# A change to a kernel

A Trainium2 kernel in Tile for eight cores. Each change is traced through the code before it is run; then its result is given, and at the end why.

## The inputs

From the reference program:

~~~python
kernel_name = 'mk_adj_preln_d1_adj_r2_a94aad'
_drawn_inputs = setup_float32
def setup_float32(seed: int=0):
    np.random.seed(seed)
    _w = jnp.asarray
    def _rec_inputs():
        import jax
        import jax.numpy as jnp
        _gk = jax.random.key(0)
        x = 7.22e-05 + 1 * jax.random.normal(jax.random.fold_in(_gk, 1), (8, 1024, 512), jnp.float32)
        _a = jax.random.bernoulli(jax.random.fold_in(_gk, 2), 0.015625, (8, 1024, 1024))
        _a = jnp.logical_or(_a, jnp.swapaxes(_a, -1, -2))
        _a = jnp.logical_or(_a, jnp.eye(1024, dtype=bool))
        _af = _a.astype(jnp.float32)
        _af = _af * jax.random.uniform(jax.random.fold_in(_gk, 3), (8, 1024, 1024), jnp.float32, 0.05, 4.42607)
        adj = _af
        return (x, adj)
    x, adj = _rec_inputs()
    def _L0_gnn_setup():
        import jax, jax.numpy as jnp
        import numpy as np
        NUM_HEADS = 16
        key = jax.random.key(0)
        ks = jax.random.split(key, 7)
        B, N, D = (16, 256, 512)
        return {'x': jax.random.normal(ks[0], (B, N, D), dtype=jnp.float32), 'spatial_encoding': jax.random.normal(ks[1], (B, N, N), dtype=jnp.float32), 'edge_encoding': jax.random.normal(ks[2], (B, N, N), dtype=jnp.float32), 'Wq': jax.random.normal(ks[3], (D, D), dtype=jnp.float32) * D ** (-0.5), 'Wk': jax.random.normal(ks[4], (D, D), dtype=jnp.float32) * D ** (-0.5), 'Wv': jax.random.normal(ks[5], (D, D), dtype=jnp.float32) * D ** (-0.5), 'Wo': jax.random.normal(ks[6], (D, D), dtype=jnp.float32) * D ** (-0.5)}
    _L0_gnn_all = _L0_gnn_setup()
    _L0_gnn_in = {k: v for k, v in _L0_gnn_all.items() if k in ('Wq', 'Wk', 'Wv', 'Wo')}
    del _L0_gnn_all
    return {'x': x, 'adj': adj, 'L0_gnn_Wq': _L0_gnn_in['Wq'], 'L0_gnn_Wk': _L0_gnn_in['Wk'], 'L0_gnn_Wv': _L0_gnn_in['Wv'], 'L0_gnn_Wo': _L0_gnn_in['Wo']}
def setup_float32(seed=0):
    import zlib
    import numpy as np
    out = dict(_drawn_inputs(seed))
    spreads = {}
    factors = {'L0_gnn_Wq': 3.331, 'L0_gnn_Wk': 3.282}
    for name, (base, spread) in spreads.items():
        noise = np.random.default_rng([zlib.crc32(name.encode()), seed]).standard_normal(out[name].shape)
        drawn = base * np.exp(spread * noise) if base else spread * noise
        out[name] = jnp.asarray(drawn.astype(out[name].dtype))
    for name, factor in factors.items():
        out[name] = (out[name] * factor).astype(out[name].dtype)
    return out
def setup_inputs():
    return {k: jnp.asarray(v).astype(jnp.bfloat16) for k, v in setup_float32(0).items()}
~~~

## The kernel

This version passes the check below.

~~~python
from concourse import mybir
import concourse.bass as bass
import concourse.masks as masks
BF = mybir.dt.bfloat16
F32 = mybir.dt.float32
ACTF = mybir.ActivationFunctionType
ALU = mybir.AluOpType
ET_ = mybir.EngineType
N, D, H, HD = 1024, 512, 16, 32
NT = N // 128
KT = D // 128
HG = 4
CH = 256
NCH = N // CH
SCALE = D ** -0.5
EPS = 1e-5
LAG = 5
FIRST_AV = 10
TAIL = 12
OPEN_AT = 50
def input_shard_spec():
    ax = ("core_a", "core_b", "hbm")
    return {"x": (ax, None, None), "adj": (ax, None, None)}
def kernel(tc, ins, outs):
    nc = tc.nc
    x, adj = ins["x"], ins["adj"]
    out = outs[0]
    with (
        tc.sbuf_pool(name="const", bufs=1) as cp,
        tc.sbuf_pool(name="work", bufs=2) as wp,
        tc.sbuf_pool(name="pp", bufs=12) as pp,
        tc.psum_pool(name="ps_s", bufs=2) as ps_s,
        tc.psum_pool(name="ps_a", bufs=1) as ps_a,
        tc.psum_pool(name="ps_m", bufs=1) as ps_m,
    ):
        xs = cp.tile([128, NT, D], BF, name="xs")
        xr = x[0].rearrange("(t p) d -> p t d", p=128)
        wall = cp.tile([128, 4, KT, D], BF, name="wall")
        wraw = {nm: wall[:, i] for i, nm in enumerate(("Wk", "Wq", "Wv", "Wo"))}
        wr = {nm: ins["L0_gnn_" + nm][:, :].rearrange("(t p) d -> p t d", p=128) for nm in wraw}
        adjs = cp.tile([128, NT, N], BF, name="adjs")
        ar = adj[0].rearrange("(t p) m -> p t m", p=128)
        for i in range(2):
            nc.sync.dma_start(out=xs[:, 2 * i:2 * i + 2, :], in_=xr[:, 2 * i:2 * i + 2, :])
        for nm in ("Wk", "Wq"):
            nc.sync.dma_start(out=wraw[nm][:, 0, :], in_=wr[nm][:, 0, :])
        nc.sync.dma_start(out=xs[:, 4:8, :], in_=xr[:, 4:8, :])
        nc.sync.dma_start(out=wraw["Wv"], in_=wr["Wv"])
        nc.sync.dma_start(out=adjs[:, 0:2, :], in_=ar[:, 0:2, :])
        nc.sync.dma_start(out=adjs[:, 2:4, :], in_=ar[:, 2:4, :])
        for nm in ("Wk", "Wq"):
            nc.sync.dma_start(out=wraw[nm][:, 1:4, :], in_=wr[nm][:, 1:4, :])
        for c in (2, 3):
            nc.sync.dma_start(out=adjs[:, 2 * c:2 * c + 2, :], in_=ar[:, 2 * c:2 * c + 2, :])
        nc.sync.dma_start(out=wraw["Wo"], in_=wr["Wo"])
        warm = cp.tile([128, 512], BF, name="warm")
        nc.gpsimd.memset(warm[:], 0.0)
        ident = cp.tile([128, 128], BF, name="ident")
        masks.make_identity(nc, ident[:])
        Vx = [cp.tile([128, H, HD + 1], BF, name=f"V{t}") for t in range(NT)]
        for t in range(NT):
            nc.gpsimd.memset(Vx[t][:, :, HD:HD + 1], 1.0)
        hT = [[cp.tile([128, 2, 512], BF, name=f"hT{h}{k}") for k in range(2)] for h in range(2)]
        hn = [cp.tile([128, D], BF, name=f"hn{t}") for t in range(NT)]
        wkq = [cp.tile([128, 2, KT, 128], BF, name=f"wkq{g}") for g in range(HG)]
        wT = {nm: cp.tile([128, KT, D], BF, name="T" + nm) for nm in ("Wv", "Wo")}
        qT = [cp.tile([128, N], BF, name=f"qT{g}") for g in range(HG)]
        kT = [cp.tile([128, N], BF, name=f"kT{g}") for g in range(HG)]
        ET = [cp.tile([128, NT, CH], BF, name=f"ET{c}") for c in range(NCH)]
        with tc.manual_schedule(engines={ET_.PE, ET_.Activation, ET_.DVE, ET_.Pool, ET_.SP}):
            def dummy(n, pool=None, name="misc"):
                p = (pool or ps_m).tile([128, 512], F32, name=name)
                for i in range(n):
                    nc.tensor.matmul(p[:], warm[:, 0:128], warm[:], start=True, stop=True, skip_group_check=True)
            sts = [cp.tile([128, 4, 6], F32, name=f"st{hf}") for hf in range(2)]
            def bn(t):
                nc.vector.bn_stats(sts[t // 4][:, t % 4, :], xs[:, t, :])
            def ln_stats(hf):
                ts = range(hf * 4, hf * 4 + 4)
                st = sts[hf]
                mv = wp.tile([128, 4, 2], F32, name="mv")
                for j, t in enumerate(ts):
                    nc.vector.bn_aggr(mv[:, j, :], st[:, j, :])
                ve = wp.tile([128, 4], F32, name="ve")
                nc.vector.tensor_scalar(ve[:], mv[:, :, 1], EPS, None, op0=ALU.add)
                sd = wp.tile([128, 4], F32, name="sd")
                nc.scalar.activation(sd[:], ve[:], ACTF.Sqrt)
                rs = wp.tile([128, 4], F32, name="rs")
                nc.vector.reciprocal(rs[:], sd[:])
                return mv, rs
            def ln_norm(hf, mv, rs, on_act, on_pool):
                nb = wp.tile([128, 4], F32, name="nb")
                nc.vector.scalar_tensor_tensor(nb[:], mv[:, :, 0], -1.0, rs[:], op0=ALU.mult, op1=ALU.mult)
                for j in range(4):
                    t = hf * 4 + j
                    if j in on_act:
                        nc.scalar.activation(hn[t][:], xs[:, t, :], ACTF.Identity, bias=nb[:, j:j + 1],
                                             scale=rs[:, j:j + 1])
                    else:
                        eng = nc.gpsimd if j in on_pool else nc.vector
                        eng.tensor_scalar(hn[t][:], xs[:, t, :], rs[:, j:j + 1], nb[:, j:j + 1],
                                          op0=ALU.mult, op1=ALU.add)
            def trans_h(hf, evac1):
                ps = [ps_m.tile([128, 2, 512], BF, name="misc"), ps_a.tile([128, 2, 512], BF, name="po")]
                for j in range(4):
                    for kt in range(KT):
                        nc.tensor.transpose(ps[kt // 2][:, kt % 2, j * 128:(j + 1) * 128],
                                            hn[hf * 4 + j][:, kt * 128:(kt + 1) * 128], ident[:])
                nc.vector.tensor_scalar(hT[hf][0][:], ps[0][:], 0.0, None, op0=ALU.max)
                evac1(hT[hf][1][:], ps[1][:])
            def relu_act(o, i):
                nc.scalar.activation(o, i, ACTF.Relu)
            def relu_dve(o, i):
                nc.vector.tensor_scalar(o, i, 0.0, None, op0=ALU.max)
            bank = {"pool": (ps_m, "misc")}
            done = {(0, 0, 0), (1, 0, 0)}
            def bank_tile(shape, dt):
                pool, name = bank["pool"]
                return pool.tile(shape, dt, name=name)
            def job_kq(g, copy=nc.vector.tensor_copy):
                p = {}
                def step(i):
                    if i == 0:
                        p[0] = bank_tile([128, 2, KT, 128], BF)
                    nm = ("Wk", "Wq")[i]
                    for kt in range(KT):
                        nc.tensor.transpose(p[0][:, i, kt, :], wraw[nm][:, g, kt * 128:(kt + 1) * 128], ident[:])
                    if i == 1:
                        copy(wkq[g][:], p[0][:])
                return [lambda i=i: step(i) for i in range(2)]
            def job_trans(nm, kh, copy=nc.vector.tensor_copy):
                p = {}
                def step(k2):
                    if k2 == 0:
                        p[0] = bank_tile([128, 2, 512], BF)
                    kt = kh * 2 + k2
                    for ot in range(KT):
                        nc.tensor.transpose(p[0][:, k2, ot * 128:(ot + 1) * 128],
                                            wraw[nm][:, ot, kt * 128:(kt + 1) * 128], ident[:])
                    if k2 == 1:
                        copy(wT[nm][:, kh * 2:kh * 2 + 2, :], p[0][:])
                return [lambda i=i: step(i) for i in range(2)]
            def job_proj(which, g, hf):
                p = {}
                dst = (kT, qT)[which]
                def step(kt):
                    if kt == 0:
                        p[0] = bank_tile([128, 512], F32)
                    nc.tensor.matmul(p[0][:], wkq[g][:, which, kt, :], hT[hf][kt // 2][:, kt % 2, :],
                                     start=kt == 0, stop=kt == KT - 1)
                    if kt == KT - 1:
                        nc.vector.tensor_copy(dst[g][:, hf * 512:(hf + 1) * 512], p[0][:])
                        done.add((which, g, hf))
                return [lambda i=i: step(i) for i in range(KT)]
            def job_v(t):
                p = {}
                def step(kt):
                    if kt == 0:
                        p[0] = bank_tile([128, H, HD], F32)
                    nc.tensor.matmul(p[0][:], hT[t // 4][kt // 2][:, kt % 2, (t % 4) * 128:(t % 4 + 1) * 128],
                                     wT["Wv"][:, kt, :], start=kt == 0, stop=kt == KT - 1)
                    if kt == KT - 1:
                        nc.vector.tensor_copy(Vx[t][:, :, 0:HD], p[0][:])
                        done.add(("v", t))
                return [lambda i=i: step(i) for i in range(KT)]
            def make_E(c):
                p = ps_s.tile([128, NT, CH], BF, name="s")
                for mt in range(NT):
                    for j in range(2):
                        nc.tensor.transpose(p[:, mt, j * 128:(j + 1) * 128],
                                            adjs[:, 2 * c + j, mt * 128:(mt + 1) * 128], ident[:])
                nc.scalar.activation(ET[c][:], p[:], ACTF.Exp, scale=2.0)
            def run(job):
                for s in job:
                    s()
            bank["pool"] = (ps_s, "s")
            dummy(8)
            for t in range(4):
                bn(t)
            mv0, rs0 = ln_stats(0)
            run(job_kq(0, copy=nc.scalar.copy))
            ln_norm(0, mv0, rs0, (2,), (3,))
            bn(4)
            bn(5)
            dummy(3, ps_s, "s")
            trans_h(0, relu_act)
            run(job_trans("Wv", 0, nc.scalar.copy))
            bn(6)
            bn(7)
            pk = ps_m.tile([128, 512], F32, name="misc")
            pq = ps_a.tile([128, 512], F32, name="po")
            for w, p in ((0, pk), (1, pq)):
                for kt in range(KT):
                    nc.tensor.matmul(p[:], wkq[0][:, w, kt, :], hT[0][kt // 2][:, kt % 2, :],
                                     start=kt == 0, stop=kt == KT - 1)
            mv1, rs1 = ln_stats(1)
            nc.scalar.copy(qT[0][:, 0:512], pq[:])
            nc.vector.tensor_copy(kT[0][:, 0:512], pk[:])
            ln_norm(1, mv1, rs1, (), (3,))
            BLK = [(0, 256), (256, 256), (512, 256), (768, 256), (768, 128), (896, 128)]
            phases = ([(c, 0) for c in range(NCH)] + [(c, g) for g in range(1, HG) for c in (0, 1)]
                      + [(c, g) for c in (2, 4, 5) for g in range(1, HG)])
            tiles = [(c, g, tp, h) for c, g in phases for tp in range(NT * BLK[c][1] // 512) for h in range(4)]
            units = [tiles[i:i + 3] for i in range(0, len(tiles), 3)]
            NU = len(units)
            fill = []
            fill.append([2, job_proj(0, 0, 1)])
            fill += [[4, job_trans("Wv", 1)]]
            for t, d in zip(range(NT), (8, 9, 9, 10, 11, 12, 12, 13)):
                fill.append([d, job_v(t)])
                if t == 4:
                    fill.append([10, job_proj(1, 0, 1)])
            for g in range(1, HG):
                d = 20 + 10 * (g - 1)
                fill += [[d, job_kq(g)], [d, job_proj(0, g, 0)], [d, job_proj(1, g, 0)], [d, job_proj(0, g, 1)]]
            fill += [[46, job_trans("Wo", 0)], [46, job_trans("Wo", 1)]]
            for g in range(1, HG):
                fill.append([47 + 5 * g, job_proj(1, g, 1)])
            E_AT = {1: 0, 5: 1, 10: 2, 15: 3}
            state = {"P": {}, "po": None, "oT": {}, "frac": 0.0}
            def geom(c, tp):
                n0, w = BLK[c]
                nk = 512 // w
                return n0, w, [tp * nk + k for k in range(nk)]
            def do_S(u):
                needed = {k for c, g, tp, h in units[u] for m in geom(c, tp)[2]
                          for k in ((0, g, m // 4), (1, g, BLK[c][0] // 512))}
                while not needed <= done:
                    one_step(u, True)
                ps = ps_s.tile([128, 3, 512], F32, name="s")
                n = len(units[u])
                for k in range(4):
                    for j, (c, g, tp, h) in enumerate(units[u]):
                        n0, w, mts = geom(c, tp)
                        if k >= len(mts):
                            continue
                        mt = mts[k]
                        nc.tensor.matmul(ps[:, j, k * w:(k + 1) * w],
                                         kT[g][h * 32:(h + 1) * 32, mt * 128:(mt + 1) * 128],
                                         qT[g][h * 32:(h + 1) * 32, n0:n0 + w],
                                         start=k == 0, stop=k == len(mts) - 1, skip_group_check=True)
                P = pp.tile([128, 3, 512], BF, name="P")
                nc.scalar.activation(P[:, 0:n], ps[:, 0:n], ACTF.Exp, scale=SCALE)
                state["P"][u] = P
            def do_mult(u):
                P = state["P"][u]
                eng = nc.gpsimd if (u % 4 == 3 and u < NU - TAIL) else nc.vector
                j = 0
                while j < len(units[u]):
                    c, g, tp, h = units[u][j]
                    e = j
                    while e < len(units[u]) and units[u][e][:3] == (c, g, tp):
                        e += 1
                    n0, w, mts = geom(c, tp)
                    eb = ET[n0 // CH][:, mts[0]:mts[-1] + 1, n0 % CH:n0 % CH + w]
                    Pv = P[:, j:e].rearrange("p j (k n) -> p j k n", n=w)
                    if e - j > 1:
                        eng.tensor_tensor(Pv, Pv, eb.unsqueeze(1).to_broadcast([128, e - j, len(mts), w]),
                                          op=ALU.mult)
                    else:
                        eng.tensor_tensor(Pv[:, 0], Pv[:, 0], eb, op=ALU.mult)
                    j = e
            av = [(u, j) for u in range(NU) for j in range(len(units[u]))]
            def do_AV(it):
                left = 4
                while av and left and max(av[0][0] + (LAG if av[0][0] < NU - TAIL else 2), FIRST_AV) <= it:
                    u, j = av[0]
                    c, g, tp, h = units[u][j]
                    n0, w, mts = geom(c, tp)
                    if not {("v", m) for m in mts} <= done:
                        break
                    av.pop(0)
                    left -= 1
                    P = state["P"][u]
                    if tp == 0 and h == 0:
                        state["po"] = ps_a.tile([128, w // 128, 4, HD + 1], F32, name="po")
                    po = state["po"]
                    for k, mt in enumerate(mts):
                        for nt in range(w // 128):
                            nc.tensor.matmul(po[:, nt, h, :], P[:, j, k * w + nt * 128:k * w + nt * 128 + 128],
                                             Vx[mt][:, g * 4 + h, :],
                                             start=(mt == 0 and h == 0 and nt == 0),
                                             stop=(mt == NT - 1 and h == 3 and nt == w // 128 - 1),
                                             skip_group_check=True)
                    if mts[-1] == NT - 1 and h == 3:
                        end_phase(c, g)
                        break
            def end_phase(c, g):
                print("DBG end", c, g, state["it"], "fill", len(fill), [(j[0], len(j[1])) for j in fill[:6]])
                po = state["po"]
                ntn = BLK[c][1] // 128
                rec = wp.tile([128, ntn, 4], F32, name=f"rec{ntn}")
                nc.vector.reciprocal(rec[:], po[:, :, :, HD])
                on = wp.tile([128, ntn, 4, HD], BF, name=f"on{ntn}")
                nc.vector.tensor_tensor(on[:], po[:, :, :, 0:HD],
                                        rec[:].unsqueeze(3).to_broadcast([128, ntn, 4, HD]), op=ALU.mult)
                add_job(1, 1, [lambda: phase_T(c, g, on)])
            later = []
            def add_job(wait, slack, job):
                later.append((state["it"] + wait, [state["it"] + wait + slack, job]))
            def release(it, force=False):
                for item in list(later):
                    if item[0] <= it or force:
                        later.remove(item)
                        at = 1 if fill and len(fill[0]) == 3 else 0
                        while at < len(fill) and fill[at][0] <= item[1][0]:
                            at += 1
                        fill.insert(at, item[1])
            oTt = [cp.tile([128, HG, 128], BF, name=f"oT{t}") for t in range(NT)]
            def phase_T(c, g, on):
                n0, w = BLK[c]
                ntn = w // 128
                p = bank_tile([128, ntn, 128], BF)
                for nt in range(ntn):
                    nc.tensor.transpose(p[:, nt, :], on[:, nt].rearrange("p h d -> p (h d)"), ident[:])
                for nt in range(ntn):
                    nc.vector.tensor_copy(oTt[n0 // 128 + nt][:, g, :], p[:, nt, :])
                if g == HG - 1 and c < len(BLK) - 1:
                    y = wp.tile([128, ntn, D], BF, name=f"y{ntn}")
                    for nt in range(ntn):
                        add_job(1, 2 + nt, job_out(c, nt, ntn, y))
            def job_out(c, nt, ntn, y):
                p = {}
                t = BLK[c][0] // 128 + nt
                def step(g):
                    if g == 0:
                        p[0] = bank_tile([128, 512], F32)
                    nc.tensor.matmul(p[0][:], oTt[t][:, g, :], wT["Wo"][:, g, :], start=g == 0, stop=g == HG - 1)
                    if g == HG - 1:
                        nc.vector.tensor_tensor(y[:, nt, :], p[0][:], xs[:, t, :], op=ALU.add)
                        if nt == ntn - 1:
                            sends.append((state["it"] + 1, c, y))
                return [lambda i=i: step(i) for i in range(HG)]
            def last_out(gs):
                t = NT - 1
                if gs[0] == 0:
                    state["fin"] = ps_s.tile([128, 512], F32, name="s")
                    nc.tensor.matmul(state["fin"][:], ident[:], xs[:, t, :], start=True, stop=False)
                for g in gs:
                    nc.tensor.matmul(state["fin"][:], oTt[t][:, g, :], wT["Wo"][:, g, :], start=False,
                                     stop=g == HG - 1)
                if gs[-1] == HG - 1:
                    y = wp.tile([128, 1, D], BF, name="y1")
                    nc.scalar.copy(y[:, 0, :], state["fin"][:])
                    exchange(len(BLK) - 1, y)
            sends = []
            land2 = cp.tile([128, 8, 2, D], BF, name="land2")
            adjv = adjs[:].rearrange("p t (h d) -> p t h d", h=2)
            wallv = wall[:].rearrange("p w (a t) d -> p (w a) t d", t=2)
            wallo = wall[:].rearrange("p w (a t) d -> p (w a) t d", t=1)
            slots_of = {0: adjv, 1: wallv, 2: land2[:], 4: wallo[:, 0:8], 5: wallo[:, 8:16]}
            outs_of = {0: adjs[:], 1: wall[:], 2: land2[:], 4: wall[:, 0:2], 5: wall[:, 2:4]}
            sem_of = {0: 0, 1: 1, 2: 2, 4: 0, 5: 1}
            state["cc"] = None
            def open_cc(blocks):
                if state["cc"]:
                    state["cc"].__exit__(None, None, None)
                state["cc"] = tc.collective(replica_groups=[list(range(8))],
                                            shared_outs=[outs_of[c] for c in blocks], sems=len(blocks))
                state["h"] = state["cc"].__enter__()
            def exchange(c, y):
                print("DBG exch", c, state["it"], NU)
                n0, w = BLK[c]
                cc = state["h"]
                recv = cc.sems[sem_of[c]]
                slots = slots_of[c]
                inc = cc.remote_dma_broadcast_einops(slots, y[:], remote_sem=recv, repeat="R p t d -> S p R t d")
                cc.wait_inc(recv, inc, acquire=[outs_of[c]])
                for r in range(8):
                    nc.sync.dma_start(out=out[r, n0:n0 + w].rearrange("(t p) d -> p t d", p=128), in_=slots[:, r])
                if c == 2:
                    open_cc((4, 5))
            banks = [(ps_m, "misc"), (ps_a, "po")]
            ended = {"misc": -1, "po": -1}
            def pick_bank(it):
                for b in banks[:2 if it < FIRST_AV - 1 else 1]:
                    if ended[b[1]] < it:
                        return b
                return None
            def one_step(it, force=False):
                job = fill[0]
                if len(job) == 2:
                    b = pick_bank(it) or (banks[0] if force else None)
                    if b is None:
                        return False
                    bank["pool"] = b
                    job.append(b[1])
                s = job[1].pop(0)
                if not job[1]:
                    fill.pop(0)
                    ended[job[2]] = it
                s()
                return True
            def run_fill(it):
                need, total = 0.0, 0
                for job in fill:
                    total += len(job[1])
                    need = max(need, total / max(1, job[0] - it))
                state["frac"] = min(state["frac"] + need, 4 if it < 12 else 2 if need < 2.3 else 3)
                while state["frac"] >= 1 and fill:
                    if not one_step(it):
                        break
                    state["frac"] -= 1
                if not fill:
                    state["frac"] = 0.0
            it = 0
            while it < NU or av or fill or later:
                state["it"] = it
                if it < NU:
                    do_S(it)
                if it == 1:
                    trans_h(1, relu_dve)
                if it in E_AT:
                    make_E(E_AT[it])
                do_AV(it)
                if it == NU:
                    last_out([0, 1])
                if it == OPEN_AT:
                    open_cc((0, 1, 2))
                if 0 < it <= NU:
                    release(it)
                    run_fill(it)
                elif it:
                    release(it, True)
                    while fill:
                        one_step(it, True)
                        release(it, True)
                for item in list(sends):
                    if item[0] <= it or it >= NU:
                        sends.remove(item)
                        exchange(*item[1:])
                if 0 < it <= NU:
                    do_mult(it - 1)
                it += 1
            last_out([2, 3])
            state["cc"].__exit__(None, None, None)
~~~

## The check

Each version is built for the chip and then run in the instruction-level simulator with its race detector on. The run must end, and the outputs must be finite and agree with the reference within bounds. A version can fail by a data race, a semaphore race, a deadlock, NaN or inf, wrong values, a read of memory that it has not written, or a refusal by the build. The simulator fills memory that was never written with NaN and refuses most reads of bytes that still belong to an earlier tile. Tile gives a tile its slot at its first write; tiles of one tag take their slots in the order in which the code first writes them, while other ready work may be reordered; a deadlock over slots is found when the kernel is built. The race detector takes semaphore waits and drains, with what follows from them, as order. Queue order serves between TensorE's matmuls and transposes, except in the row-tile case below; on another engine it does not order a compute instruction's write after an earlier compute instruction's read, whatever the distance. It also counts as data races, when nothing orders them, two engines on one PSUM bank and 32-partition quadrant, reads included; two matmuls from different row tiles of one tiling mode into one bank and quadrant; and two Pool instructions in which different Q7 cores both read or both write the same 16 partitions, the cores being counted from each operand's start partition. A wait on an engine's compute instruction covers its earlier compute instructions. Most reads of SBUF or PSUM bytes last written under another tensor's name are refused, padding included.

## Change 1, to the kernel above

~~~diff
--- before.py
+++ after.py
@@ -15,9 +15,9 @@
 SCALE = D ** -0.5
 EPS = 1e-5
 LAG = 5
-FIRST_AV = 10
+FIRST_AV = 7
 TAIL = 12
-OPEN_AT = 50
+OPEN_AT = 44
 def input_shard_spec():
     ax = ("core_a", "core_b", "hbm")
     return {"x": (ax, None, None), "adj": (ax, None, None)}
@@ -28,7 +28,7 @@
     with (
         tc.sbuf_pool(name="const", bufs=1) as cp,
         tc.sbuf_pool(name="work", bufs=2) as wp,
-        tc.sbuf_pool(name="pp", bufs=12) as pp,
+        tc.sbuf_pool(name="pp", bufs=9) as pp,
         tc.psum_pool(name="ps_s", bufs=2) as ps_s,
         tc.psum_pool(name="ps_a", bufs=1) as ps_a,
         tc.psum_pool(name="ps_m", bufs=1) as ps_m,
@@ -57,9 +57,10 @@
         nc.gpsimd.memset(warm[:], 0.0)
         ident = cp.tile([128, 128], BF, name="ident")
         masks.make_identity(nc, ident[:])
-        Vx = [cp.tile([128, H, HD + 1], BF, name=f"V{t}") for t in range(NT)]
-        for t in range(NT):
-            nc.gpsimd.memset(Vx[t][:, :, HD:HD + 1], 1.0)
+        Vx = [[cp.tile([128, 4, 4, HD + 1], BF, name=f"V{g}{q}") for q in range(2)] for g in range(HG)]
+        for g in range(HG):
+            for q in range(2):
+                nc.gpsimd.memset(Vx[g][q][:, :, :, HD:HD + 1], 1.0)
         hT = [[cp.tile([128, 2, 512], BF, name=f"hT{h}{k}") for k in range(2)] for h in range(2)]
         hn = [cp.tile([128, D], BF, name=f"hn{t}") for t in range(NT)]
         wkq = [cp.tile([128, 2, KT, 128], BF, name=f"wkq{g}") for g in range(HG)]
@@ -139,6 +140,7 @@
                                             wraw[nm][:, ot, kt * 128:(kt + 1) * 128], ident[:])
                     if k2 == 1:
                         copy(wT[nm][:, kh * 2:kh * 2 + 2, :], p[0][:])
+                        done.add((nm, kh))
                 return [lambda i=i: step(i) for i in range(2)]
             def job_proj(which, g, hf):
                 p = {}
@@ -152,17 +154,20 @@
                         nc.vector.tensor_copy(dst[g][:, hf * 512:(hf + 1) * 512], p[0][:])
                         done.add((which, g, hf))
                 return [lambda i=i: step(i) for i in range(KT)]
-            def job_v(t):
+            def job_v(g, q):
                 p = {}
-                def step(kt):
-                    if kt == 0:
-                        p[0] = bank_tile([128, H, HD], F32)
-                    nc.tensor.matmul(p[0][:], hT[t // 4][kt // 2][:, kt % 2, (t % 4) * 128:(t % 4 + 1) * 128],
-                                     wT["Wv"][:, kt, :], start=kt == 0, stop=kt == KT - 1)
-                    if kt == KT - 1:
-                        nc.vector.tensor_copy(Vx[t][:, :, 0:HD], p[0][:])
-                        done.add(("v", t))
-                return [lambda i=i: step(i) for i in range(KT)]
+                def step(j):
+                    if j == 0:
+                        p[0] = bank_tile([128, 4, 4, HD], F32)
+                    for kt in range(KT):
+                        nc.tensor.matmul(p[0][:, j], hT[q][kt // 2][:, kt % 2, j * 128:(j + 1) * 128],
+                                         wT["Wv"][:, kt, g * 128:(g + 1) * 128],
+                                         start=j == 0 and kt == 0, stop=j == 3 and kt == KT - 1,
+                                         skip_group_check=True)
+                    if j == 3:
+                        nc.vector.tensor_copy(Vx[g][q][:, :, :, 0:HD], p[0][:])
+                        done.add(("v", g, q))
+                return [lambda i=i: step(i) for i in range(4)]
             def make_E(c):
                 p = ps_s.tile([128, NT, CH], BF, name="s")
                 for mt in range(NT):
@@ -198,25 +203,20 @@
             nc.vector.tensor_copy(kT[0][:, 0:512], pk[:])
             ln_norm(1, mv1, rs1, (), (3,))
             BLK = [(0, 256), (256, 256), (512, 256), (768, 256), (768, 128), (896, 128)]
-            phases = ([(c, 0) for c in range(NCH)] + [(c, g) for g in range(1, HG) for c in (0, 1)]
-                      + [(c, g) for c in (2, 4, 5) for g in range(1, HG)])
+            phases = ([(c, 0) for c in (0, 1, 2)] + [(c, g) for g in range(1, HG) for c in (0, 1)]
+                      + [(2, g) for g in range(1, HG)] + [(c, g) for c in (4, 5) for g in range(HG)])
             tiles = [(c, g, tp, h) for c, g in phases for tp in range(NT * BLK[c][1] // 512) for h in range(4)]
             units = [tiles[i:i + 3] for i in range(0, len(tiles), 3)]
             NU = len(units)
-            fill = []
-            fill.append([2, job_proj(0, 0, 1)])
-            fill += [[4, job_trans("Wv", 1)]]
-            for t, d in zip(range(NT), (8, 9, 9, 10, 11, 12, 12, 13)):
-                fill.append([d, job_v(t)])
-                if t == 4:
-                    fill.append([10, job_proj(1, 0, 1)])
-            for g in range(1, HG):
-                d = 20 + 10 * (g - 1)
-                fill += [[d, job_kq(g)], [d, job_proj(0, g, 0)], [d, job_proj(1, g, 0)], [d, job_proj(0, g, 1)]]
-            fill += [[46, job_trans("Wo", 0)], [46, job_trans("Wo", 1)]]
-            for g in range(1, HG):
-                fill.append([47 + 5 * g, job_proj(1, g, 1)])
-            E_AT = {1: 0, 5: 1, 10: 2, 15: 3}
+            fill = [[2, job_proj(0, 0, 1)], [5, job_trans("Wv", 1)], [6, job_v(0, 0)], [8, job_v(0, 1)],
+                    [10, job_proj(1, 0, 1)]]
+            for g, d in ((1, 15), (2, 26), (3, 36)):
+                fill += [[d, job_kq(g)], [d, job_proj(0, g, 0)], [d, job_proj(1, g, 0)], [d, job_proj(0, g, 1)],
+                         [d + 3, job_v(g, 0)], [d + 5, job_v(g, 1)]]
+            fill += [[42, job_trans("Wo", 0)], [42, job_trans("Wo", 1)]]
+            for g, d in ((1, 47), (2, 52), (3, 57)):
+                fill.append([d, job_proj(1, g, 1)])
+            E_AT = {1: 0, 5: 1, 10: 2, 20: 3}
             state = {"P": {}, "po": None, "oT": {}, "frac": 0.0}
             def geom(c, tp):
                 n0, w = BLK[c]
@@ -267,7 +267,7 @@
                     u, j = av[0]
                     c, g, tp, h = units[u][j]
                     n0, w, mts = geom(c, tp)
-                    if not {("v", m) for m in mts} <= done:
+                    if not {("v", g, m // 4) for m in mts} <= done:
                         break
                     av.pop(0)
                     left -= 1
@@ -278,7 +278,7 @@
                     for k, mt in enumerate(mts):
                         for nt in range(w // 128):
                             nc.tensor.matmul(po[:, nt, h, :], P[:, j, k * w + nt * 128:k * w + nt * 128 + 128],
-                                             Vx[mt][:, g * 4 + h, :],
+                                             Vx[g][mt // 4][:, mt % 4, h, :],
                                              start=(mt == 0 and h == 0 and nt == 0),
                                              stop=(mt == NT - 1 and h == 3 and nt == w // 128 - 1),
                                              skip_group_check=True)
@@ -415,7 +415,7 @@
                 do_AV(it)
                 if it == NU:
                     last_out([0, 1])
-                if it == OPEN_AT:
+                if it >= OPEN_AT and not state["cc"] and {("Wo", 0), ("Wo", 1)} <= done:
                     open_cc((0, 1, 2))
                 if 0 < it <= NU:
                     release(it)
~~~

### Trace

1. Hunks in order.
 - `FIRST_AV` 10 to 7 and `OPEN_AT` 50 to 44: first AV matmul, last use of the `po` bank by fill jobs, opening of the collective.
 - `pp` goes from 12 slots to 9 (tag `P`).
 - `Vx` becomes `Vx[g][q]`, shape [128, 4, 4, 33]; the memsets of the ones column follow.
 - `job_trans` adds `(nm, kh)` to `done`.
 - `job_v(g, q)` uses one PSUM bank for four key tiles of one head group.
 - `phases` drops (3, 0) and adds (4, 0) and (5, 0); fill deadlines change; `E_AT` moves chunk 3 from 15 to 20.
 - `do_AV` tests `("v", g, m // 4)` and reads `Vx[g][mt // 4][:, mt % 4, h, :]`.
 - `open_cc` opens once both Wo transposes are issued.

2. Counts. Phases: (0,0), (1,0), (2,0), six of blocks 0 and 1, three of (2,g), all of 16 tiles, then eight of 8 tiles. 12·16 + 8·8 = 256 tiles, hence 86 units as before, the last with one tile. Blocks 0, 1, 2, 4, 5 cover rows 0 to 1023 with all four groups each. `oTt[6][:, 0]` and `oTt[7][:, 0]`, once written by (3,0), now come from (4,0) and (5,0). ET[3] serves both through `n0 // CH` = 3 and `n0 % CH` = 0 or 128.

3. `job_v` in PSUM: [128, 4, 4, 32] fp32 is 2048 bytes, one bank. Does a single `start` suffice for four column ranges? Only j=0, kt=0 has it. The Trainium skill's PSUM page says `first_mm` clears the bits of the whole bank on the quadrants written, and later matmuls overwrite where the bit is clear. So kt=0 of j=1 overwrites columns 128 to 255 and kt=1..3 add; j=3 likewise. All 128 partitions are written each time, so no quadrant stays stale. Each j has its own columns and only the first matmul has `start`, so no group clears another.

4. `job_v` indices: `hT[q][kt // 2][:, kt % 2, j*128:...]` is key tile 4q+j; `wT["Wv"][:, kt, g*128:...]` is heads 4g to 4g+3. AV reads mt//4, mt%4, h: the same mapping. Columns 0:32 come from DVE, column 32 from the Pool memsets, issued earlier. The copy has three free dimensions at most and goes PSUM to SBUF on DVE, which is legal. V's total bytes do not change, and `pp` shrinks.

5. Can a fill job hold `po` when AV opens its tile at it=7? That would place the job's remaining matmuls behind a matmul waiting for them. Run by hand; need is the largest total over remaining trips, mostly set by deadline 15:
 - it=1: need 4, four steps of proj(0,0,1) on misc.
 - it=2: 28/13, both steps of Wv half 1 on misc.
 - it=3 and 4: two steps each, v(0,0) done at 4.
 - it=5: v(0,1) starts; misc ended at 4, below 5, so misc is picked first.
 - it=6: v(0,1) done; the next job finds misc ended at 6 and only one bank offered, so it stops.
 No fill job ever takes `po` there. The last `po` user before AV is `trans_h(1)` at it=1, evacuated by `relu_dve`.

6. First AV: it=7 tiles 0–3, it=8 tiles 4–7 (v(0,0)), it=9 tiles 8–11 (v(0,1), done at 6), it=10 tiles 12–15 and end of (0,0). By it=12 it has caught up with the lag of 5.

7. Nine P slots: exp(u+9) waits for AV(u). A cycle needs AV(u) to stand on PE behind S(u+11), which waits for exp(u+9) through the two `ps_s` slots. AV(0) is issued at it=7, against a limit of 10. With lag 5, the slack is five trips. Can a late V job use that up? From it=6 only misc serves, and a finished job blocks a new start in the same trip, so a four-step job takes about two trips.
 - Group 1: projections end near 15, v(1,0) near 18, v(1,1) near 21; their AV starts at 21 and 23.
 - Group 2: `do_S(26)` forces the first projections; v(2,0) near 30, v(2,1) near 34; due 31 and 34.
 - Group 3: `do_S(37)` and `do_S(40)` force the projections; v(3,0) near 42, v(3,1) near 45; due 42 and 45.
 A slip of one or two trips stays within five, and AV moves four tiles against three.

8. Q and K before use: (2,0) starts at unit 10, and proj(1,0,1) finishes at 8. (0,1), (0,2), (0,3), (2,1) start at units 16, 26, 37, 48; `while not needed <= done: one_step(u, True)` emits any missing projection first.

9. Is the collective open too early or too late? Opening exposes `adjs`, `wall`, `land2` to remote writes. The input in `adjs` is last read by `make_E(3)` at it=20. The weights in `wall` are last read by the Wo transposes; all `job_kq` and Wv jobs in `fill` have lower deadlines and precede them, and the others are run before it. The new test demands both Wo halves issued, so no local read of the weights in `wall` follows it. Too late? The Wo jobs fall near 46–47, and `do_S(48)`, needing proj(1,1,1) with deadline 47, forces them at latest; the opening is at 48. (0,3) ends near 47, then phase_T, two output jobs and `sends`: past 50. `state["h"]` exists then, and `job_out` reads `wT["Wo"]` after both transposes.

10. The second collective: (2,3) ends at tile 191, it=68, so `exchange(2)` and `open_cc((4, 5))` come near 74. (4,3) ends at 79, its output job ends at 82, and `exchange(4)` follows at 83. Order is kept; the new test cannot fire again because `state["cc"]` is set.

11. Does `last_out([0, 1])` at it=86 find `oTt[7]` groups 0 and 1 written? Tail: it=78 tiles 219–222, 79 tile 223, 80–81 (5,0), 82–83 (5,1), 84–85 (5,2), 86–87 (5,3). `phase_T(5,0)` waits behind `job_out` of block 4 and runs at 83; `phase_T(5,1)` runs at 84. Both precede 86. Groups 2 and 3 are transposed by 87, before `last_out([2, 3])`.

12. Work slots: `on1` and `rec1` have two slots, and narrow phases end two or three trips apart, with phase_T one or two trips later; reuse two phases on has its reader issued already. For `on2`, the slowest case is (0,2): transpose near 43, slot reused at 47.

13. Forecast: no fault is found. The riskiest change is the earlier AV with nine P slots and one bank; v(0,1) finishing at it=6, and the slack of five trips afterwards, keep the waits acyclic. For remote writes into `wall`, the closing line is `{("Wo", 0), ("Wo", 1)} <= done`. The remaining doubt is the estimated middle fill schedule. The version is expected to pass.

Verdict before the run: it passes the check (chance of passing: 88 in 100).

### Result

The version passed the check.

## Why change 1 passed

A near version failed with a data race:

~~~text
concourse.bass_interp.WorkerRaceCondition: Worker process crashed during simulation: 1 (exit code 1), 2 (exit code 1), 3 (exit code 1), 4 (exit code 1), 5 (exit code 1), 6 (exit code 1), 7 (exit code 1), 8 (exit code 1)
Worker 1 raised bass_rust.RaceCondition: Multi-core race on wall_113: prior op issued by core 0, current op issued by core 6 (detected on core 0)
WRITE(wall_113) without proper synchronization with prior op READ(wall_113) which is core 0 PE instruction #2283, but this WRITE is only synchronized with core 0 PE instructions through #2246.
[cut]
~~~

From that version to this one:

~~~diff
--- before.py
+++ after.py
@@ -18,5 +18,5 @@
 FIRST_AV = 7
 TAIL = 12
-OPEN_AT = 46
+OPEN_AT = 44
 def input_shard_spec():
     ax = ("core_a", "core_b", "hbm")
@@ -141,4 +141,5 @@
                     if k2 == 1:
                         copy(wT[nm][:, kh * 2:kh * 2 + 2, :], p[0][:])
+                        done.add((nm, kh))
                 return [lambda i=i: step(i) for i in range(2)]
             def job_proj(which, g, hf):
@@ -415,5 +416,5 @@
                 if it == NU:
                     last_out([0, 1])
-                if it == OPEN_AT:
+                if it >= OPEN_AT and not state["cc"] and {("Wo", 0), ("Wo", 1)} <= done:
                     open_cc((0, 1, 2))
                 if 0 < it <= NU:
~~~

The change could most easily have broken at the opening of the first collective. `outs_of` makes `wall` the landing buffer of block 1, while the Wo transposes still read `wraw["Wo"]`, a slice of `wall`. Those reads must be issued on this core before `open_cc((0, 1, 2))`, since the opening is what lets peers write.

The near version opened at a bare `it == OPEN_AT` with 46. Its message names a WRITE to `wall_113` issued by core 6 against core 0's PE read #2283, with order only through PE #2246. The read is a Wo transpose, since PE reads `wall` only in the `job_kq`, Wv and Wo transposes: every `job_kq` and Wv job is run before `fill` is built or stands earlier in `fill` (deadline 36 or less, against 42), and `do_S(37)` forces the last `job_kq`.

This version lets `job_trans` record `done.add((nm, kh))` and opens only when `{("Wo", 0), ("Wo", 1)} <= done`. The last read of the weights in `wall` therefore precedes the opening at whatever trip the fill schedule reaches it, and `OPEN_AT` is only a lower bound. `do_S(48)`, needing `proj(1, 1, 1)` behind both Wo jobs, forces them by 48. The older kernel had only the fixed 50. The rule comes from the message and the code: a peer's write needs synchronisation with this core's earlier read.

On a chip. No chip run of this version is shown, and a pass in the simulator leaves that open.

The trace in hindsight. The forecast was right, and step 9 decided it: no local read of the weights in `wall` follows the new test.

Step 5 is false at "finds misc ended at 6 and only one bank offered, so it stops". Recounted, `frac` is about 0.92 after two steps at it=6, so the loop simply ends; `po` stays free either way.

Step 7 is false at "against a limit of 10". `make_E(2)` at it=10 takes the `s` slot of S(9) before `do_AV(10)`, so the limit for unit 0 is 9; AV at 7 still meets it.

Step 9 is false at "the opening is at 48". Recounted, the Wo halves are transposed at trips 45 and 46, so the test first holds at trip 47; the order is the same.

Step 12 is false at "the slowest case is (0,2)". The transpose of (1,2) stands behind both Wo jobs and runs at 47, five trips after its phase ended at 42; its slot is reused at 52. It is also false at "phase_T one or two trips later": (4,0) ends at 71 and its `phase_T` runs at 74, behind the output jobs of block 2, still before its slot is reused at 76.

The middle fill times in steps 7, 9, 10 and 12 ("near") were estimates. The pass settles the P-slot doubt for the build. The near version's race fits Wo reads issued after the opening at 46.

To carry over. When an input buffer is reused as a landing buffer for peers, check that the opening is tied to the last local read being issued, not to a loop count, especially when a change moves the fill schedule.
